# A change to a kernel

A Trainium2 kernel in raw Bass. Each change is traced through the code before it is run; then its result is given, and at the end why.

## The inputs

From the reference program:

~~~python
kernel_name = 'mk_adaln_attn_ffn_d1_seqx_r4_e9f8de'
~~~

The reference program's inputs, by name, type and shape:

~~~text
x: float32 [4, 512, 512]
cond_2048: float32 [4, 512]
L0_cond_coupling: float32 [512, 512]
L0_cond_bias: float32 [512]
L0_attn_Wqkv_w: float32 [1536, 512]
L0_attn_Wqkv_b: float32 [1536]
L0_cond2_ada_w: float32 [512, 3072]
L0_cond2_ada_b: float32 [3072]
L0_cond2_qkv_w: float32 [512, 6144]
L0_cond2_qkv_b: float32 [6144]
L0_cond2_out_w: float32 [2048, 512]
L0_cond2_out_b: float32 [512]
L0_cond2_ffn_w1: float32 [512, 2048]
L0_cond2_ffn_b1: float32 [2048]
L0_cond2_ffn_w2: float32 [2048, 512]
L0_cond2_ffn_b2: float32 [512]
L0_ffn_up_weight: float32 [2048, 512]
L0_ffn_down_weight: float32 [512, 2048]
L0_ffn_up_scale: float32 [2048]
L0_ffn_down_scale: float32 [512]
L0_ffn_output_scale: float32 [1]
~~~

## The kernel

This version passes the check below. Parts that the changes do not touch are left out, as marked.

~~~python
from contextlib import ExitStack
import numpy as np
import concourse.bass as bass
from concourse import mybir
F32 = mybir.dt.float32
F32R = mybir.dt.float32r
F16 = mybir.dt.float16
BF16 = mybir.dt.bfloat16
ALU = mybir.AluOpType
ACT = mybir.ActivationFunctionType
AX = mybir.AxisListType
P = 128
B, T, D = 4, 512, 512
C = D // P
TOK = B * T
TT = T // P
# ... lines 17 to 20 left out
HALVES = (slice(0, C // 2), slice(C // 2, C))
# ... lines 22 to 27 left out
class Count:
    def __init__(self, sem, start=0):
        self.sem, self.now = sem, start
    def inc(self, ins, by=1):
        ins.then_inc(self.sem, by)
        self.now += by
        return self.now
# ... lines 35 to 40 stand in the diff
def scan_phase(nc, io, x_dram, u_dram, swapped_dram, v_dram, ada_dram):
    sems = []
    with ExitStack() as ctx:
        def sb(n, s, d): return ctx.enter_context(nc.sbuf_tensor(n, s, d))
        def ps(n): return ctx.enter_context(nc.psum_tensor(n, [P, 512], F32))
        def sem(n):
            sems.append(nc.alloc_semaphore(n))
            return sems[-1]
# ... lines 49 to 52 left out
        rows = sb("rows", [P, 4, D], F32)
        coup = sb("coup", [P, C, D], F32)
        cond_rows = sb("cond_rows", [B, D], F32)
        wT = sb("wT", [P, 3, C, D], F32)
        w_hi = sb("w_hi", [P, 3, C, D], F16)
        w_lo = sb("w_lo", [P, 3, C, D], F16)
# ... lines 59 to 61 left out
        tanh_parts = sb("tanh_parts", [P, 2, C, B, 2], F16)
# ... lines 63 to 82 left out
        banks = [ps(f"bank{i}") for i in range(4)]
        ada_bank, fill_bank = ps("ada_bank"), ps("fill_bank")
        wq = wT[:, :, :, :].rearrange("p i c d -> p (i c d)").bitcast(F16).rearrange("p (a c n) -> p a c n", a=2, c=C)
# ... lines 86 to 92 stand in the diff
        ada_w = [xT[:, i, 0:ADA_PER, :].rearrange("p b t -> p (b t)").rearrange("p (k n) -> p k n", k=C) for i in range(ADA_SLOTS)]
        s_rows = [sem(f"s_rows{i}") for i in range(2)]
        s_coup, s_small, s_tr, s_ev, s_w, s_pre = [sem("s_" + n) for n in ("coup", "small", "tr", "ev", "w", "pre")]
        s_bias, s_drive, s_ones = sem("s_bias"), sem("s_drive"), sem("s_ones")
# ... lines 97 to 99 left out
        s_tf = sem("s_tf")
        s_tl = sem("s_tl")
        s_mm = sem("s_mm")
# ... lines 103 to 109 stand in the diff
        s_ada_w = [sem(f"s_ada_w{i}") for i in range(ADA_SLOTS)]
        s_wq = [sem(f"s_wq{i}") for i in range(4)]
        s_qk_bias, s_key, s_turned, s_free, s_whi, s_wlo = [sem("s_" + n) for n in ("qk_bias", "key", "turned", "free", "whi", "wlo")]
        s_hi, s_split, s_tail, s_group, s_u = [sem("s_" + n) for n in ("hi", "split", "tail", "group", "u_out")]
# ... lines 114 to 116 left out
        WT = 3 * D // P
        UNSCALE = 1.0 / (STATE_SCALE * TURN_SCALE)
        FREE_TURNS = 2 * WT
        STORES = 9 * C + 4
        def chunk_of(t):
            c, at = t // CHUNK, t % CHUNK - SPLIT_STEPS
            return c, at // 4 if c >= 1 and 0 <= at < 4 * GROUPS0 else None, at % 4
        @block.sync
        def _(sp):
# ... lines 126 to 133 left out
            def load_weights(m):
                if m >= 4:
                    sp.wait_ge(s_turned, m - 3)
# ... lines 137 to 140 left out
            with nc.allow_non_contiguous_dma(reason="bias values, once"):
                sp.dma_start(qk_bias[:, :], io["L0_attn_Wqkv_b"][0:2 * D].rearrange("(m p) -> p m", p=P)).then_inc(s_qk_bias, 16)
# ... lines 143 to 156 left out
            def store_qk(c, g):
                at = slice(c * CHUNK, (c + 1) * CHUNK)
                of = u_out[:, 2 * g:2 * g + 2, :].rearrange("p e (b t) -> p (e b) t", b=B)
                sp.dma_start(u_dram[:, 2 * g * B:(2 * g + 2) * B, at], of).then_inc(s_u, 16)
# ... lines 161 to 169 stand in the diff
                    store_qk(c, g)
                for pair in range(2):
                    store_v(c, pair)
# ... lines 173 to 176 left out
            for g in range(C):
                sp.wait_ge(s_free, done + 2 * g + 2)
                store_qk(CHUNKS - 1, g)
            for pair in range(2):
                sp.wait_ge(s_free, done + 2 * C + 2 * pair + 2)
                store_v(CHUNKS - 1, pair)
            sp.wait_ge(s_out, 16)
            sp.wait_ge(s_u, 16 * STORES * CHUNKS)
        @block.scalar
        def _(act):
# ... lines 187 to 193 left out
            for j in range(2 * PAIRS):
                b, i = j // TT, j % TT
                act.wait_ge(s_ev, 3 * C + j + 1)
                for c in range(C):
                    last = act.activation(drive[:, c, b, i * P:(i + 1) * P], xT[:, c, b, i * P:(i + 1) * P], ACT.Identity,
                                          bias=bias_s[:, c:c + 1], scale=SCALE)
                last.then_inc(s_drive, 1)
            def one_step(t, behind=None):
                for s in range(STAGES):
                    u = s % 2
                    for half, at in enumerate(HALVES):
                        act.wait_ge(s_q, t * 2 * STAGES + (2 * s + half + 1))
                        act.activation(tanh_parts[:, u, at, :, 0], ys[:, s, at, :, 2], ACT.Tanh, scale=1.0 / SCALE).then_inc(s_th, 1)
                        act.activation(tanh_full[:, u, at], ys[:, s, at, :, 2], ACT.Tanh, scale=1.0 / SCALE).then_inc(s_tf, 1)
                    if behind is not None:
# ... lines 209 to 211 left out
            def turned(m, s):
                half, of = s % 2, slice(s % 2 * 2 * P, s % 2 * 2 * P + 2 * P)
                if s < 2:
                    if s == 0:
                        act.wait_ge(s_turned, m + 1)
                        if m >= 2:
                            act.wait_ge(s_wlo, 2 * (m - 1))
                    act.activation(scaled[:, m % 2, of], fill_bank[:, of], ACT.Copy, scale=TURN_SCALE).then_inc(s_free, 1)
                else:
                    act.wait_ge(s_free, 2 * m + half + 1)
                    act.activation(wq[:, 0, 2 * half:2 * half + 2, m * P:(m + 1) * P], scaled[:, m % 2, of].rearrange("p (c n) -> p c n", c=2),
                                   ACT.Copy).then_inc(s_whi, 1)
            def take_qk(m, bank):
# ... lines 225 to 231 stand in the diff
                    act.wait_ge(s_u, 16 * STORES * (c - 1))
                if g < 2 * C:
                    take_qk(g, fill_bank)
# ... lines 235 to 237 left out
            for t in range(T):
# ... lines 239 to 243 left out
                if t == TURN_AT + 2 * WT:
                    act.wait_ge(s_qk_bias, 16)
                    act.activation(qk_bias[:, C:2 * C], qk_bias[:, C:2 * C], ACT.Copy, scale=KEY_SCALE).then_inc(s_key, 1)
                    act.wait_ge(s_key, 1)
                c, g, at = chunk_of(t)
                if g is not None and at == 3:
# ... lines 250 to 256 left out
            act.wait_ge(s_u, 16 * STORES * (CHUNKS - 1))
# ... lines 258 to 264 left out
        def _(pe):
# ... lines 266 to 286 left out
            pe.wait_ge(s_ones, 1)
# ... lines 288 to 296 left out
            def turn(m, c):
                if c == 0:
                    pe.wait_ge(s_wq[m % 4], 16 * (m // 4 + 1))
                    if m >= 1:
                        pe.wait_ge(s_free, 2 * m)
                last = pe.matmul(fill_bank[:, c * P:(c + 1) * P], rows[:, m % 4, c * P:(c + 1) * P], identity[:, :],
                                 is_transpose=True, start=(c == 0), stop=(c == C - 1), skip_group_check=True)
                if c == C - 1:
                    last.then_inc(s_turned, 1)
# ... lines 306 to 312 left out
            def behind(i, product, free):
                def of(s):
                    x = 4 * i + s
                    if x == 0:
                        pe.wait_ge(s_free, free)
# ... lines 318 to 379 left out
            for j in range(GROUPS0):
                if j >= 4:
                    pe.wait_ge(s_free, FREE_TURNS + GROUPS0 * (CHUNKS - 1) + j - 3)
                for x in range(12):
# ... lines 384 to 388 left out
                    else:
                        pair = (j - 2 * C) // 2
# ... lines 391 to 393 left out
        def _(v):
            v.memset(scratch[:, 0:4], 0.0).then_inc(s_pre, 1)
            v.wait_ge(s_small, 48)
            v.tensor_scalar(bias_s[:, :], bias_c[:, :], SHIFT_P, SCALE, ALU.subtract, ALU.mult).then_inc(s_bias, 1)
            for k in range(C):
                v.wait_ge(s_tr, k + 1)
                for i, gain in enumerate((H, 2 * H, H / 3)):
                    v.tensor_scalar(wT[:, i, k, :], banks[k][:, :], gain * SCALE, None, ALU.mult).then_inc(s_ev, 1)
# ... lines 402 to 404 left out
            v.tensor_tensor(w_lo[:, :, :, :], wT[:, :, :, :], w_hi[:, :, :, :], ALU.subtract).then_inc(s_w, 1)
# ... lines 406 to 415 left out
            v.tensor_scalar(p[:, :, :], condT[:, :, :], SHIFT_P, SCALE, ALU.subtract, ALU.mult).then_inc(s_p, 1)
            for i in range(4):
                last = v.memset(banks[i][:, 0:C // 2 * B * 3], 1.0)
            last.then_inc(s_ones, 1)
            v.tensor_scalar(ys[:, 0, :, :, 2], condT[:, :, :], SCALE, None, ALU.mult).then_inc(s_q, 2)
            v.wait_ge(s_q, 2)
            v.wait_ge(s_ones, 1)
# ... lines 423 to 434 left out
            def low_part(t, s, half):
                u, at = s % 2, HALVES[half]
                v.wait_ge(s_tf, t * 2 * STAGES + (2 * s + half + 1))
                v.tensor_tensor(tanh_parts[:, u, at, :, 1], tanh_full[:, u, at], tanh_parts[:, u, at, :, 0],
                                ALU.subtract).then_inc(s_tl, 1)
            def result(t, s, between=None):
                u, to = s % 2, (s + 1) % STAGES
                for half, at in enumerate(HALVES):
# ... lines 443 to 445 left out
                    v.tensor_tensor_scan(ys[:, to, at].rearrange("p c b n -> p (c b n)"), mix[:, at].rearrange("p c b n -> p (c b n)"),
                                         banks[2 * u + half][:, 0:C // 2 * B * 3], 0.0, ALU.mult, ALU.add).then_inc(s_q, 1)
# ... lines 448 to 509 left out
            def stage_3(t):
# ... lines 511 to 519 left out
                own("base", v.tensor_tensor(mix[:, :, :, 1], slope[:, :, :], known[:, 3], ALU.add))
# ... lines 521 to 533 left out
            for k in range(C):
                of, high, low = [trace[:, k, :, T + 1 - CHUNK:T + 1]] + [states[:, a, k, :].rearrange("p (b t) -> p b t", b=B) for a in (0, 1)]
                v.tensor_copy(high, of).then_inc(s_hi, 1)
                v.wait_ge(s_hi, C * (CHUNKS - 1) + k + 1)
                v.tensor_tensor(low, of, high, ALU.subtract).then_inc(s_tail, 1)
        @block.gpsimd
        def _(g):
            f = EPSILON * H / 3
            values = [1 - 4 * THIRD, H / 3, f, 2 * f, STATE_SCALE / SCALE]
            by_rest, by_third_h, by_f, by_two_f, by_state = [factors[:, i] for i in range(len(values))]
# ... lines 544 to 549 stand in the diff
            def tt(out, a, b, op):
                return g.tensor_tensor(out, a, b, op)
            def own(ins):
# ... lines 553 to 558 left out
            def weights_low(m, half):
                g.wait_ge(s_whi, 2 * m + half + 1)
                to = wq[:, :, 2 * half:2 * half + 2, m * P:(m + 1) * P]
                g.tensor_tensor(to[:, 1], scaled[:, m % 2, half * 2 * P:(half + 1) * 2 * P].rearrange("p (c n) -> p c n", c=2), to[:, 0],
                                ALU.subtract).then_inc(s_wlo, 1)
            def states_part(c, part, k):
                of = trace[:, k, :, (c - 1) * CHUNK + 1:c * CHUNK + 1]
                high, low = [states[:, a, k, :].rearrange("p (b t) -> p b t", b=B) for a in (0, 1)]
                if part == 0:
                    if k == 0 and c >= 2:
                        g.wait_ge(s_group, GROUPS0 * (c - 1))
                    g.tensor_copy(high, of).then_inc(s_hi, 1)
                else:
                    g.wait_ge(s_hi, C * (c - 1) + k + 1)
                    g.tensor_tensor(low, of, high, ALU.subtract).then_inc(s_split, 1)
            def one_step(t, at, behind=None):
                g.tensor_copy(drive_now[:, :, :], drive[:, :, :, bass.ds(at, 1)].rearrange("p c b o -> p c (b o)")).then_inc(s_now, 1)
                g.wait_ge(s_now, t + 1)
                g.wait_ge(s_p, t + 1)
                tt(net[:, :, :], drive_now[:, :, :], p[:, :, :], ALU.subtract).then_inc(s_net, 1)
                g.wait_ge(s_clip, t + 1)
                g.wait_ge(s_rate, t * 3 + 1)
                own(tt(gq[:, 0], q[:, :, :], by_rest, ALU.mult))
                g.wait_ge(s_net, t + 1)
                of_net = own(tt(gq[:, 1], net[:, :, :], by_third_h, ALU.mult))
                kept = own(tt(trace[:, :, :, bass.ds(at, 1)].rearrange("p c b o -> p c (b o)"), q[:, :, :], by_state, ALU.mult))
                after(of_net)
                tt(thirds[:, 0], gq[:, 0], gq[:, 1], ALU.add).then_inc(s_third, 1)
# ... lines 587 to 596 left out
                both = own(tt(gp[:, 3], gp[:, 2], gp[:, 0], ALU.add))
                after(both)
                tt(p_sum[:, :, :], gp[:, 3], p[:, :, :], ALU.add).then_inc(s_psum, 1)
# ... lines 600 to 614 left out
            plain(TURN_AT + 2 * WT + 4, CHUNK - TURN_AT - 2 * WT - 4)
            for c in range(1, CHUNKS):
                for i in range(SPLIT_STEPS):
                    if i % UNROLL == 0:
                        settle()
                    one_step(c * CHUNK + i, c * CHUNK + i, lambda: states_part(c, i // C, i % C))
                plain(c * CHUNK + SPLIT_STEPS, CHUNK - SPLIT_STEPS)
            g.wait_ge(s_clip, T + 1)
            tt(trace[:, :, :, T], q[:, :, :], by_state, ALU.mult).then_inc(s_trace, 1)
    nc.clear_and_free_semaphores(sems)
    nc.all_engine_barrier()
PARTS = (0, 1)
def product(pe, out, weight, activation, chunks):
    n = 0
    for k in range(chunks):
        for a, b in PRODUCTS:
# ... lines 631 to 641 stand in the diff
class Tile:
    def __init__(self, n):
        self.n, self.row, self.g, self.of_k = n, n // (2 * M0), n // 2 % M0, n % 2 == 1
# ... lines 645 to 650 stand in the diff
    if first % 3 == 0 and 0 <= first < ROUNDS:
        return TILES[2 * (first // 3)]
    first = k + 2
# ... lines 654 to 662 stand in the diff
        def sb(n, s, d=F32): return ctx.enter_context(nc.sbuf_tensor(n, s, d))
        def sem(n):
            sems.append(nc.alloc_semaphore(n))
            return sems[-1]
        def ps(n): return ctx.enter_context(nc.psum_tensor(n, [P, 512], F32))
        score_bank = [ps(f"m_scores{j}") for j in range(4)]
        turn_bank = [ps(f"m_turned{i}") for i in range(2)]
        out_bank = ps("m_out")
        identity = sb("ident2", [P, P])
        identity_h = sb("identity_h", [P, P], F16)
        mask = sb("mask", [P, P])
        mask_h = sb("mask_h", [P, P], F16)
        cos, sin = sb("cos", [P, T]), sb("sin", [P, T])
        v_bias = sb("v_bias", [P, C])
# ... lines 677 to 689 stand in the diff
        s_ident, s_const = sem("c_ident"), sem("c_const")
        s_half = sem("c_half")
# ... lines 692 to 700 stand in the diff
        use_of, uses = {}, 0
        for k in range(ROUNDS + 3):
            if 0 <= k - 1 < ROUNDS:
                for j in range(4):
                    use_of[k - 1, j] = uses
                    uses += 1
            if k >= 3 and (k - 3) % 12 == 11:
# ... lines 708 to 713 stand in the diff
            at = 0
            for i in ROUND_TILES[k % 3]:
                yield at, (i + 1) * P
                at += (i + 1) * P
        def out_columns(k, j, i):
            tiles = ROUND_TILES[k % 3]
            at = (j * len(tiles) + tiles.index(i)) * (DH0 + 1)
            return at, at + DH0 + 1
        @block.sync
        def _(sp):
            def load_tile(t):
                at = t.n % SLOTS
                if t.n >= SLOTS:
                    sp.wait_ge(s_ta, t.n - SLOTS + 1)
                    sp.wait_ge(s_tb, t.n - SLOTS + 1)
                sp.dma_start(u[:, at, :], u_dram[:, t.n % (2 * M0) * B + t.row, :]).then_inc(s_u[at], 16)
# ... lines 730 to 737 stand in the diff
                load_tile(t)
            load_v(0)
            load_x(0)
            for t in TILES[2:2 * M0]:
                load_tile(t)
            for row in range(B):
                if row + 1 < B:
# ... lines 745 to 751 stand in the diff
                    load_x(row + 1)
            sp.wait_ge(s_out, 16 * B)
        @block.gpsimd
        def _(g):
            g.dma_start(identity[:, :], io["const_identity"]).then_inc(s_ident, 16)
            g.dma_start(mask[:, :], io["const_mask"][:, 0:P]).then_inc(s_const, 16)
            g.dma_start(cos[:, :], io["const_cos"]).then_inc(s_const, 16)
# ... lines 759 to 769 stand in the diff
                    g.wait_ge(s_rot, t.n)
                g.tensor_tensor(turn_a[:, :], u[:, t.n % SLOTS, :], cos[:, :], ALU.mult).then_inc(s_ta, 1)
            def rotate_sum(t):
# ... lines 773 to 776 left out
                g.tensor_tensor(turned[:, :], turn_a[:, :], turn_b[:, :], ALU.add).then_inc(s_rot, 1)
            def rotated_low(t):
                g.wait_ge(s_rhi, t.n + 1)
                g.tensor_tensor(qk[1][:, t.m, :], turned[:, :], qk[0][:, t.m, :].bitcast(F32), ALU.subtract).then_inc(s_rlo, 1)
            for k in range(-AHEAD, ROUNDS):
                now, older = tile_at(k), tile_at(k - 1)
                if now:
                    rotate_first(now)
                if older:
                    rotated_low(older)
                if now:
                    rotate_sum(now)
        @block.tensor
        def _(pe):
            pe.wait_ge(s_ident, 16)
            def scores(k):
                g, tiles = k // 3 % M0, ROUND_TILES[k % 3]
                if k % 3 == 0:
                    pe.wait_ge(s_rlo, 2 * (k // 3) + 2)
                for j in range(4):
                    if k >= 1:
                        pe.wait_ge(s_exped, 4 * (k - 1) + j + 1)
                    for n, (at, wide) in enumerate(pieces(k)):
                        pe.matmul(score_bank[j][:, at + wide - P:at + wide], identity_h[:, :], mask_h[:, :], start=(n == 0), stop=False,
                                  skip_group_check=True)
                for (at, wide), i in zip(pieces(k), tiles):
                    for n, (a, b) in enumerate(PRODUCTS):
                        for j in range(4):
                            of = slice(DH0 * j, DH0 * j + DH0)
                            last = pe.matmul(score_bank[j][:, at:at + wide], qk[a][of, g, i * P:(i + 1) * P], qk[b][of, M0 + g, 0:wide],
                                             start=False, stop=(n == 2), skip_group_check=True)
                            if i == tiles[-1] and n == 2:
                                last.then_inc(s_scored, 1)
            def turn(k, j):
# ... lines 811 to 844 stand in the diff
                last.then_inc(s_turned, 1)
            pe.wait_ge(s_half, 1)
            for k in range(ROUNDS + 3):
                turning, valuing = 0 <= k - 1 < ROUNDS, 0 <= k - 2 < ROUNDS
                if k < ROUNDS:
# ... lines 850 to 857 left out
                        values(k - 2, j)
                if (k - 3) % 12 == 11 and k >= 3:
                    for c in range(C):
# ... lines 861 to 872 stand in the diff
                    act.wait_ge(s_scored, 4 * (12 * (t.row - 1) + 3 * t.g + 3))
                act.activation(qk[0][:, t.m, :], turned[:, :], ACT.Copy).then_inc(s_rhi, 1)
            def exps(k, j):
                act.wait_ge(s_peaked, 4 * k + j + 1)
                if k >= 2:
                    act.wait_ge(s_turned, use_of[k - 2, j] + 1)
# ... lines 879 to 902 stand in the diff
                v.wait_ge(s_scored, 4 * k + j + 1)
                for n, (at, wide) in enumerate(pieces(k)):
                    last = v.reduce_max(shift[:, j, n:n + 1], score_bank[j][:, at:at + wide], AX.X, negate=True)
                last.then_inc(s_peaked, 1)
            def rotate_second(t):
                v.wait_ge(s_swapped[t.n % SLOTS], 16 * (t.n // SLOTS + 1))
# ... lines 909 to 922 stand in the diff
                v.wait_ge(s_valued, k + 1)
                of = out_bank[:, 0:n * (DH0 + 1)].rearrange("p (n d) -> p n d", n=n)
                v.reciprocal(inverse[:, 0:n], of[:, :, DH0]).then_inc(s_inverse, 1)
                v.wait_ge(s_inverse, k + 1)
                if k >= 12:
                    v.wait_ge(s_turned, use_of["row", k // 12 - 1, C - 1] + 1)
                to = tokens[:, tiles[0]:tiles[-1] + 1, g * P:(g + 1) * P].rearrange("p i (j d) -> p j i d", j=4)
                v.tensor_tensor(to, of[:, :, 0:DH0].rearrange("p (j i) d -> p j i d", j=4),
                                inverse[:, 0:n].rearrange("p (j i o) -> p j i o", j=4, o=1).to_broadcast([P, 4, len(tiles), DH0]),
                                ALU.mult).then_inc(s_taken, 1)
            def add_row(row):
                v.wait_ge(s_x, 16 * (row + 1))
                for c in range(C):
# ... lines 936 to 959 stand in the diff
                    finish(k - 2)
    nc.clear_and_free_semaphores(sems)
    nc.all_engine_barrier()
ADA = 6 * D // P
# ... lines 964 to 967 left out
GROUP = 4
GROUPS = H1 // GROUP
INNER = H1 * DH1
# ... lines 971 to 974 left out
    def __init__(self, n, kind, a, b=0):
        self.n, self.kind, self.a, self.b = n, kind, a, b
class Plan:
    def __init__(self):
        self.all, self.slots, self.place = [], [], {}
        self.norms = [(1, 0, None), (1, 1, 0), (1, 2, 11), (2, 0, 19), (1, 3, 27), (2, 1, 35), (2, 2, 51), (2, 3, None)]
        self.lead = [self.add("mean", 0), self.add("var", 0), self.add("q", 0), self.add("k", 0)]
        self.weights = []
        for u in range(HEADS):
            g, r = u // GROUP, u % GROUP
            slot = {}
            if r < 2:
                for x, name in enumerate("AB"):
                    slot[name] = self.add("v", g, 2 * r + x)
                if r == 0:
                    self.weights.append(("v", g))
            elif g >= 1:
                for x, name in enumerate("AB"):
                    slot[name] = self.add("o", g - 1, 2 * (r - 2) + x)
# ... lines 994 to 1005 left out
        last = len(self.norms) - 1
# ... lines 1007 to 1013 left out
    def add(self, kind, a, b=0):
# ... lines 1015 to 1020 left out
def attention_phase(nc, io, xa_dram, ada_dram, n1_dram, n2_dram, base_dram):
    sems = []
    plan = Plan()
    with ExitStack() as ctx:
        def sb(n, s, d=F32): return ctx.enter_context(nc.sbuf_tensor("t_" + n, s, d))
        def ps(n): return ctx.enter_context(nc.psum_tensor("t_" + n, [P, 512], F32))
        def sem(n):
            sems.append(nc.alloc_semaphore("t_" + n))
            return sems[-1]
        score_bank, turn_bank = [ps(f"scores{i}") for i in range(2)], [ps(f"turned{i}") for i in range(2)]
        out_bank, bank = ps("out"), [ps(f"bank{i}") for i in range(3)]
# ... lines 1032 to 1043 left out
        val = [sb(f"v{p}", [P, 2, TT, GROUP * DH1], F32R) for p in PARTS]
        att = [sb(f"a{p}", [P, 2, GROUP, T], F32R) for p in PARTS]
        probs = sb("probs", [P, TT, T])
        pt = [sb(f"pt{p}", [P, TT, TT, P], F32R) for p in PARTS]
# ... lines 1048 to 1058 left out
        s_turned, s_high, s_low, s_valued, s_ahi, s_alo = [sem(n) for n in ("turned", "high", "low", "valued", "ahi", "alo")]
# ... lines 1060 to 1087 left out
        def _(sp):
# ... lines 1089 to 1094 left out
            def load_vo(w):
# ... lines 1096 to 1099 left out
                of = qkv_w[:, :, 2 * INNER + g * 512:2 * INNER + (g + 1) * 512] if kind == "v" else out_w[:, g * GROUP:(g + 1) * GROUP, :]
                sp.dma_start(raw_vo[:, :, :], of).then_inc(s_rvo, 16)
# ... lines 1102 to 1156 left out
        def _(g):
            def weights_low(h):
                for x in range(2):
                    g.wait_ge(s_qkhi, 2 * h + x + 1)
                    g.tensor_tensor(w_qk[1][:, x], raw_qk[:, x], w_qk[0][:, x].bitcast(F32), ALU.subtract).then_inc(s_qklo, 1)
            def weights_vo_low(w):
                g.wait_ge(s_vohi, w + 1)
                g.tensor_tensor(w_vo[1][:, :, :], raw_vo[:, :, :], w_vo[0][:, :, :].bitcast(F32), ALU.subtract).then_inc(s_volo, 1)
            weights_low(0)
            weights_vo_low(0)
            for u in range(HEADS):
# ... lines 1168 to 1172 left out
                for j in plan.steps(u, 0):
                    for c in range(C):
                        g.wait_ge(s_nxhi, C * j + c + 1)
                        g.tensor_tensor(parts[1][:, c, :], norm_source(j)[:, c, :], parts[0][:, c, :].bitcast(F32), ALU.subtract).then_inc(s_nxlo, 1)
                for j in plan.steps(u, 3):
                    for c in range(C):
                        g.wait_ge(s_nqhi, C * j + c + 1)
                        g.tensor_tensor(parts[1][:, c, :], src[:, c, :], parts[0][:, c, :].bitcast(F32), ALU.subtract).then_inc(s_nqlo, 1)
        @block.tensor
        def _(pe):
# ... lines 1183 to 1247 left out
            def turn(u, i):
# ... lines 1249 to 1254 left out
                last.then_inc(s_turned, 1)
            def values(u):
# ... lines 1257 to 1268 left out
                last.then_inc(s_valued, 1)
# ... lines 1270 to 1302 left out
        def _(act):
# ... lines 1304 to 1307 left out
            def weights_high(h):
                for x in range(2):
# ... lines 1310 to 1312 left out
                    act.activation(w_qk[0][:, x], raw_qk[:, x], ACT.Copy).then_inc(s_qkhi, 1)
            def weights_vo_high(w):
# ... lines 1315 to 1318 left out
                act.activation(w_vo[0][:, :, :], raw_vo[:, :, :], ACT.Copy).then_inc(s_vohi, 1)
            def take(unit):
                act.wait_ge(s_proj, unit.n + 1)
                of = bank[unit.n % 3]
                if unit.kind == "v":
                    if unit.a >= 2:
                        act.wait_ge(s_valued, GROUP * (unit.a - 1))
                    act.activation(val[0][:, unit.a % 2, unit.b, :], of[:, :], ACT.Copy).then_inc(s_uhi, 1)
# ... lines 1327 to 1330 left out
                act.activation((q_p, k_p)[x][0][:, :], of[:, :], ACT.Identity, bias=bias[:, x * H1 + unit.a % H1:x * H1 + unit.a % H1 + 1]).then_inc(s_uhi, 1)
            def high(u, i):
                act.wait_ge(s_turned, 4 * u + i + 1)
                if i == 0 and u >= 1:
                    act.wait_ge(s_valued, u)
                act.activation(pt[0][:, i], turn_bank[i % 2][:, :].rearrange("p (j t) -> p j t", j=TT), ACT.Copy).then_inc(s_high, 1)
            def exp(u, i):
                act.wait_ge(s_peaked, 2 * u + i // 2 + 1)
                if u >= 1:
                    act.wait_ge(s_turned, 4 * (u - 1) + i + 1)
                act.activation(probs[:, i, :], score_bank[i % 2][:, :], ACT.Exp, bias=shift[:, i:i + 1], scale=SCORE_SCALE,
                               accum_out=sums[:, i:i + 1]).then_inc(s_exped, 1)
            def att_high(u):
                group, h = u // GROUP, u % GROUP
                act.wait_ge(s_valued, u + 1)
# ... lines 1346 to 1349 left out
            def norm_high(j, c):
# ... lines 1351 to 1357 left out
                act.activation(parts[0][:, c, :], norm_source(j)[:, c, :], ACT.Copy).then_inc(s_nxhi, 1)
# ... lines 1359 to 1361 left out
            def norm_square_high(j, c):
                act.wait_ge(s_nsq, C * j + c + 1)
                act.wait_ge(s_cent, C * j + C)
                act.activation(parts[0][:, c, :], src[:, c, :], ACT.Copy).then_inc(s_nqhi, 1)
# ... lines 1366 to 1456 left out
        def _(v):
# ... lines 1458 to 1463 left out
            def take(unit):
                of = bank[unit.n % 3]
# ... lines 1466 to 1475 left out
                if unit.kind == "v":
                    v.tensor_tensor(val[1][:, unit.a % 2, unit.b, :], of[:, :], val[0][:, unit.a % 2, unit.b, :].bitcast(F32),
                                    ALU.subtract).then_inc(s_ulo, 1)
                    return
                x = 0 if unit.kind == "q" else 1
                hi, lo = [(q_p, k_p)[x][p][:, :] for p in PARTS]
                at = x * H1 + unit.a % H1
                v.scalar_tensor_tensor(out=lo, in0=of[:, :], scalar=bias[:, at:at + 1], in1=hi.bitcast(F32), op0=ALU.add,
                                       op1=ALU.subtract).then_inc(s_ulo, 1)
            def peaks(u, pair):
# ... lines 1486 to 1489 left out
                of = slice(2 * pair, 2 * pair + 2)
                v.tensor_scalar(shift[:, of], peak[:, of], -SCORE_SCALE, None, ALU.mult).then_inc(s_peaked, 1)
            def low(u, i):
                v.wait_ge(s_high, 4 * u + i + 1)
                v.tensor_tensor(pt[1][:, i], turn_bank[i % 2][:, :].rearrange("p (j t) -> p j t", j=TT), pt[0][:, i].bitcast(F32),
                                ALU.subtract).then_inc(s_low, 1)
            def normalise(u, pair):
                v.wait_ge(s_exped, 4 * u + 2 * pair + 2)
                of = slice(2 * pair, 2 * pair + 2)
                own(v.reciprocal(inverse[:, of], sums[:, of]))
                for i in (2 * pair, 2 * pair + 1):
                    v.tensor_scalar(probs[:, i, :], probs[:, i, :], inverse[:, i:i + 1], None, ALU.mult).then_inc(s_normed, 1)
            def att_low(u):
                group, h = u // GROUP, u % GROUP
                v.wait_ge(s_ahi, u + 1)
                v.scalar_tensor_tensor(out=att[1][:, group % 2, h, :], in0=out_bank[:, :], scalar=bias[:, 2 * H1 + u % H1:2 * H1 + u % H1 + 1],
                                       in1=att[0][:, group % 2, h, :].bitcast(F32), op0=ALU.add, op1=ALU.subtract).then_inc(s_alo, 1)
            def norm_low(j, c):
                v.wait_ge(s_nxhi, C * j + c + 1)
                v.tensor_tensor(parts[1][:, c, :], norm_source(j)[:, c, :], parts[0][:, c, :].bitcast(F32), ALU.subtract).then_inc(s_nxlo, 1)
            def norm_centre(j, c):
                if c == 0:
                    v.wait_ge(s_proj, plan.place["mean", j, 0].n + 1)
                v.tensor_tensor(centred[:, c, :], norm_source(j)[:, c, :], bank[plan.place["mean", j, 0].n % 3][:, :], ALU.subtract).then_inc(s_cent, 1)
            def norm_square_low(j, c):
                v.wait_ge(s_nqhi, C * j + c + 1)
                v.tensor_tensor(parts[1][:, c, :], src[:, c, :], parts[0][:, c, :].bitcast(F32), ALU.subtract).then_inc(s_nqlo, 1)
            def norm_root_start(j):
# ... lines 1518 to 1521 left out
                v.tensor_scalar(var[:, :], bank[unit.n % 3][:, :], LN_EPS, None, ALU.add).then_inc(s_nvar, 1)
# ... lines 1523 to 1525 left out
            def norm_root_end(j):
# ... lines 1527 to 1529 left out
                v.scalar_tensor_tensor(out=rstd[:, :], in0=var[:, :], scalar=1.5, in1=inv[:, :], op0=ALU.add, op1=ALU.mult).then_inc(s_rstd, 1)
            def norm_scale(j, c):
# ... lines 1532 to 1534 left out
                v.scalar_tensor_tensor(out=centred[:, c, :], in0=centred[:, c, :], scalar=one_plus[:, kind - 1, c, row:row + 1], in1=rstd[:, :],
                                       op0=ALU.mult, op1=ALU.mult).then_inc(s_nscaled, 1)
            def norm_out_low(j, c):
# ... lines 1538 to 1540 left out
                v.scalar_tensor_tensor(out=norm_out(j)[1][:, c, :], in0=centred[:, c, :], scalar=ada[:, at, row:row + 1],
                                       in1=norm_out(j)[0][:, c, :].bitcast(F32), op0=ALU.add, op1=ALU.subtract).then_inc(s_nolo, 1)
            v.memset(mean_f[:, :], 1.0 / D).then_inc(s_mean_f, 1)
# ... lines 1544 to 1630 left out
def ffn_phase(nc, io, sign, parts_dram, ada_dram, base_dram, result):
    with ExitStack() as ctx:
        tag = "b_" if sign else "g_"
        def sb(n, s, d=F32): return ctx.enter_context(nc.sbuf_tensor(tag + n, s, d))
        def sem(n): return ctx.enter_context(nc.semaphore(tag + n))
# ... lines 1636 to 1675 left out
        def part(p, n):
# ... lines 1677 to 1816 left out
        def _(act):
            def ready(n):
                act.wait_ge(s_raw[n % RAW], 16 * (n // RAW + 1))
                act.activation(part(0, n), raw[:, n % RAW], ACT.Copy).then_inc(s_whi, 1)
# ... lines 1821 to 1826 left out
            def x_high(b):
# ... lines 1828 to 1830 left out
                act.activation(x_p[0][:, b % 2], x32[:, b % 2], ACT.Copy).then_inc(s_xhi, 1)
# ... lines 1832 to 1841 left out
            for g in range(B * HT):
# ... lines 1843 to 1846 left out
                if sign:
                    act.activation(h[:, g % 2, :], hb[g % 2][:, :], ACT.Relu, scale=per_hidden[:, j:j + 1]).then_inc(s_act, 1)
# ... lines 1849 to 1856 left out
                act.activation(h_p[0][:, g % 2, :], h[:, g % 2, :], ACT.Copy).then_inc(s_hhi, 1)
# ... lines 1858 to 1866 left out
        def _(v):
            def weight_low(n):
                v.wait_ge(s_whi, n + 1)
                v.tensor_tensor(part(1, n), raw[:, n % RAW], part(0, n).bitcast(F32), ALU.subtract).then_inc(s_wlo, 1)
            def x_low(b):
                v.wait_ge(s_xhi, b + 1)
                v.tensor_tensor(x_p[1][:, b % 2], x32[:, b % 2], x_p[0][:, b % 2].bitcast(F32), ALU.subtract).then_inc(s_xlo, 1)
            def hidden_low(g):
                v.wait_ge(s_hhi, g + 1)
                v.tensor_tensor(h_p[1][:, g % 2, :], h[:, g % 2, :], h_p[0][:, g % 2, :].bitcast(F32), ALU.subtract).then_inc(s_hlo, 1)
            def finish(b):
                v.wait_ge(s_base, 16 * (b + 1))
                for m in range(C):
# ... lines 1880 to 1882 left out
                    v.scalar_tensor_tensor(out=(final if sign else base)[:, m, :], in0=acc[m][:, :], scalar=gate[:, m, b:b + 1],
                                           in1=base[:, m, :], op0=ALU.mult, op1=ALU.add).then_inc(s_done, 1)
# ... lines 1885 to 1919 left out
def constants():
    half = DH0 // 2
    inv = (np.float32(1.0) / np.float32(10000.0) ** (np.arange(0, DH0, 2, dtype=np.float32) / np.float32(DH0))).astype(np.float32)
    freqs = np.outer(np.arange(T, dtype=np.float32), inv).astype(np.float32)
    lane = np.arange(P) % DH0
    cos = np.cos(freqs).astype(np.float32).T[lane % half]
    sin = np.sin(freqs).astype(np.float32).T[lane % half] * np.where(lane < half, -1.0, 1.0).astype(np.float32)[:, None]
    mask = np.where(np.arange(T)[None, :] > np.arange(P)[:, None], NEG_INF, 0.0).astype(np.float32)
    return {"const_identity": np.eye(P, dtype=np.float32), "const_cos": np.ascontiguousarray(cos),
            "const_sin": np.ascontiguousarray(sin), "const_mask": mask}
def program(nc, io, out):
# ... lines 1931 to 1937 stand in the diff
    scan_phase(nc, io, x_dram, u_dram, swapped_dram, v_dram, ada_dram)
    causal_phase(nc, io, x_dram, u_dram, swapped_dram, v_dram, xa_dram)
    attention_phase(nc, io, xa_dram, ada_dram, n1, n2, x3_base)
    ffn_phase(nc, io, False, n2, ada_dram, x3_base, x3_dram)
    ffn_phase(nc, io, True, [x3_dram], None, xa_dram, out)
def kernel(**inputs):
# ... lines 1944 to 1949 left out
    for name, a in host.items():
        arrays[name + "_dram"] = a
        io[name] = nc.dram_tensor(name + "_dram", a.shape, mybir.dt.from_np(a.dtype), kind="ExternalInput").ap()
    out = nc.dram_tensor("out_dram", (B, T, D), F32, kind="ExternalOutput").ap()
    program(nc, io, out)
    return run_bass_kernel_spmd(nc, [arrays], core_ids=[0]).results[0]["out_dram"]
~~~

## The check

Each version is built for the chip and then run in the instruction-level simulator with its race detector on. The run must end, and the outputs must be finite and agree with the reference within bounds. A version can fail by a data race, a semaphore race, a deadlock, NaN or inf, wrong values, a read of memory that it has not written, or a refusal by the build. The simulator fills memory that was never written with NaN and refuses most reads of bytes that still belong to an earlier tile. The race detector takes semaphore waits and drains, with what follows from them, as order. Queue order serves between TensorE's matmuls and transposes, except in the row-tile case below; on another engine it does not order a compute instruction's write after an earlier compute instruction's read, whatever the distance. It also counts as data races, when nothing orders them, two engines on one PSUM bank and 32-partition quadrant, reads included; two matmuls from different row tiles of one tiling mode into one bank and quadrant; and two Pool instructions in which different Q7 cores both read or both write the same 16 partitions, the cores being counted from each operand's start partition. A wait on an engine's compute instruction covers its earlier compute instructions. Most reads of SBUF or PSUM bytes last written under another tensor's name are refused, padding included.

## Change 1, to the kernel above

~~~diff
--- before.py
+++ after.py
@@ -35,6 +35,7 @@
 ADA_AT, ADA_PER, ADA_SLOTS = 32, 3, 4
 TURN_AT, CHUNK, SPLIT_STEPS, GROUPS0 = 8, 64, 8, 12
 CHUNKS = T // CHUNK
+H0, DH0 = 16, 32
 STATE_SCALE, TURN_SCALE = 64.0, 256.0
 PRODUCTS = ((0, 0), (0, 1), (1, 0))
 KEY_SCALE = float(1.0 / np.sqrt(D // 16))
@@ -86,7 +87,7 @@
         scaled = sb("scaled", [P, 2, D], F32)
         states = sb("states", [P, 2, C, B * CHUNK], F16)
         u_out = sb("u_out", [P, 2 * C, B * CHUNK], F32)
-        v_out = sb("v_out", [P, 2, D], F32)
+        v_out = sb("v_out", [P, 2, H0, DH0 + 1], F32)
         qk_bias = sb("qk_bias", [P, 2 * C], F32)
         ada = sb("ada", [P, ADA, B], F32)
         ada_bias = sb("ada_bias", [P, ADA], F32)
@@ -103,7 +104,7 @@
         s_rate = sem("s_rate")
         s_net, s_third, s_psum, s_p = sem("s_net"), sem("s_third"), sem("s_psum"), sem("s_p")
         s_dve, s_pool = sem("s_dve"), sem("s_pool")
-        s_now, s_factors = sem("s_now"), sem("s_factors")
+        s_now, s_factors, s_v_ones = sem("s_now"), sem("s_factors"), sem("s_v_ones")
         s_trace = sem("s_trace")
         s_table, s_out = sem("s_table"), sem("s_out")
         s_x_out, s_ada_bias, s_ada, s_ada_done = sem("s_x_out"), sem("s_ada_bias"), sem("s_ada"), sem("s_ada_done")
@@ -161,9 +162,10 @@
                 for i in range(8):
                     to = 16 * (i ^ 1)
                     sp.dma_start(swapped_dram[to:to + 16, 2 * g * B:(2 * g + 2) * B, at], of[16 * i:16 * i + 16]).then_inc(s_u, 16)
+            sp.wait_ge(s_v_ones, 1)
             def store_v(c, pair):
                 for b in range(2):
-                    sp.dma_start(v_dram[2 * pair + b, c * CHUNK:(c + 1) * CHUNK, :], v_out[CHUNK * b:CHUNK * b + CHUNK, pair, :]).then_inc(s_u, 16)
+                    sp.dma_start(v_dram[2 * pair + b, c * CHUNK:(c + 1) * CHUNK, :], v_out[CHUNK * b:CHUNK * b + CHUNK, pair].rearrange("p h n -> p (h n)")).then_inc(s_u, 16)
             for c in range(CHUNKS - 1):
                 sp.wait_ge(s_free, FREE_TURNS + GROUPS0 * (c + 1))
                 for g in range(C):
@@ -225,7 +227,9 @@
                 act.activation(u_out[:, m % C * 2 + m // C, :], bank[:, 0:B * CHUNK], ACT.Identity, bias=qk_bias[:, m:m + 1],
                                scale=UNSCALE if m < C else UNSCALE * KEY_SCALE).then_inc(s_free, 1)
             def take_v(pair, n, bank):
-                act.activation(v_out[:, pair, n * 2 * P:(n + 1) * 2 * P], bank[:, 0:2 * P], ACT.Copy, scale=UNSCALE).then_inc(s_free, 1)
+                heads = slice(n * H0 // 2, (n + 1) * H0 // 2)
+                act.activation(v_out[:, pair, heads, 0:DH0], bank[:, 0:2 * P].rearrange("p (h n) -> p h n", n=DH0), ACT.Copy,
+                               scale=UNSCALE).then_inc(s_free, 1)
             def take(c, g):
                 act.wait_ge(s_group, GROUPS0 * (c - 1) + g + 1)
                 if g == 0 and c >= 2:
@@ -544,6 +548,7 @@
             for i, value in enumerate(values):
                 last = g.memset(factors[:, i], value)
             last.then_inc(s_factors, 1)
+            g.memset(v_out[:, :, :, DH0], 1.0).then_inc(s_v_ones, 1)
             g.wait_ge(s_factors, 1)
             g.wait_ge(s_drive, 2 * PAIRS)
             n = 0
@@ -631,11 +636,8 @@
             last = pe.matmul(out, weight(a, k), activation(b, k), start=(n == 0), stop=(n == 3 * chunks - 1))
             n += 1
     return last
-H0, DH0 = 16, 32
 M0 = D // P
 NEG_INF = -10000.0
-PT_SCALE = 8192.0
-V_SCALE = 64.0
 ROUND_TILES = ((0, 1), (2,), (3,))
 ROUND_BLOCKS = [[(i, j) for i in tiles for j in range(i + 1)] for tiles in ROUND_TILES]
 ROUNDS = B * M0 * 3
@@ -645,6 +647,7 @@
         self.m = M0 + self.g if self.of_k else self.g
 AHEAD = 4
 SLOTS = 4
+ACT_HEADS = 3
 TILES = [Tile(n) for n in range(2 * M0 * B)]
 def tile_at(k):
     first = k + 3
@@ -654,9 +657,6 @@
     if first % 3 == 0 and 0 <= first < ROUNDS:
         return TILES[2 * (first // 3) + 1]
     return None
-def value_at(k):
-    row, tile = (k + AHEAD) // 12, (k + AHEAD) % 12
-    return (row, tile) if tile < TT and 0 <= row < B else None
 def causal_phase(nc, io, x_dram, u_dram, swapped_dram, v_dram, xa_dram):
     sems = []
     with ExitStack() as ctx:
@@ -677,13 +677,11 @@
         xb = sb("xb", [P, C, T])
         u = sb("u", [P, SLOTS, T])
         swapped = sb("swapped", [P, SLOTS, T])
-        v_in = sb("v_in", [P, 2, TT, D])
+        val = sb("val", [P, 2, TT, H0, DH0 + 1])
         turn_a, turn_b, turned = [sb(n, [P, T]) for n in ("turn_a", "turn_b", "turned")]
         qk = [sb(f"qk_{p}", [P, 2 * M0, T], F32R) for p in ("hi", "lo")]
-        val_hi = sb("val_hi", [P, 2, TT, H0, DH0 + 1], F16)
-        val_lo = sb("val_lo", [P, 2, TT, H0, DH0], F16)
         probs = sb("probs", [P, 2, 4, T])
-        pt = [sb(f"pt_{p}", [P, 2, 4, T], F16) for p in ("hi", "lo")]
+        pt = sb("pt", [P, 2, 4, T])
         inverse = sb("inverse", [P, 8])
         shift = sb("shift", [P, 4, 2])
         tokens = sb("o_tokens", [P, TT, D])
@@ -692,9 +690,8 @@
         s_u, s_swapped = [[sem(f"c_{n}{i}") for i in range(SLOTS)] for n in ("u", "sw")]
         s_v = [sem(f"c_v{i}") for i in range(2)]
         s_ta, s_tb, s_rot, s_rhi, s_rlo = [sem("c_" + n) for n in ("ta", "tb", "rot", "rhi", "rlo")]
-        s_vhi, s_vlo, s_ones = [sem("c_" + n) for n in ("vhi", "vlo", "ones")]
         s_scored, s_peaked, s_exped = sem("c_scored"), sem("c_peaked"), sem("c_exped")
-        s_turned, s_high, s_freed = sem("c_turned"), sem("c_high"), sem("c_freed")
+        s_turned, s_freed_act, s_freed_dve = sem("c_turned"), sem("c_freed_act"), sem("c_freed_dve")
         s_valued, s_inverse, s_taken = sem("c_valued"), sem("c_inverse"), sem("c_taken")
         s_x, s_out = sem("c_x"), sem("c_out")
         block = ctx.enter_context(nc.Block())
@@ -708,6 +705,14 @@
                 for c in range(C):
                     use_of["row", (k - 3) // 12, c] = uses
                     uses += 1
+        freed, by_act, by_dve = [], 0, 0
+        for head in use_of:
+            if head[0] != "row" and head[1] < ACT_HEADS:
+                by_act += 1
+                freed.append((s_freed_act, by_act))
+            else:
+                by_dve += 1
+                freed.append((s_freed_dve, by_dve))
         def width(k):
             return len(ROUND_BLOCKS[k % 3]) * P
         def pieces(k):
@@ -730,8 +735,9 @@
                 sp.dma_start(swapped[:, at, :], swapped_dram[:, t.n % (2 * M0) * B + t.row, :]).then_inc(s_swapped[at], 16)
             def load_v(row):
                 if row >= 2:
-                    sp.wait_ge(s_vlo, TT * (row - 1))
-                sp.dma_start(v_in[:, row % 2], v_dram[row].rearrange("(i p) d -> p i d", p=P)).then_inc(s_v[row % 2], 16)
+                    sp.wait_ge(s_valued, 12 * (row - 1))
+                sp.dma_start(val[:, row % 2].rearrange("p i h n -> p i (h n)"),
+                             v_dram[row].rearrange("(i p) d -> p i d", p=P)).then_inc(s_v[row % 2], 16)
             def load_x(row):
                 sp.dma_start(xb[:, :, :], x_dram[:, :, row, :]).then_inc(s_x, 16)
             for t in TILES[0:2]:
@@ -745,7 +751,7 @@
                     load_v(row + 1)
                     for t in TILES[2 * M0 * (row + 1):2 * M0 * (row + 2)]:
                         load_tile(t)
-                sp.wait_ge(s_freed, use_of["row", row, C - 1] + 1)
+                sp.wait_ge(*freed[use_of["row", row, C - 1]])
                 sp.dma_start(xa_dram[:, :, row, :], xb[:, :, :]).then_inc(s_out, 16)
                 if row + 1 < B:
                     sp.wait_ge(s_out, 16 * (row + 1))
@@ -759,11 +765,6 @@
             g.dma_start(sin[:, :], io["const_sin"]).then_inc(s_const, 16)
             with nc.allow_non_contiguous_dma(reason="512 bias values, once"):
                 g.dma_start(v_bias[:, :], io["L0_attn_Wqkv_b"][2 * D:3 * D].rearrange("(m p) -> p m", p=P)).then_inc(s_const, 16)
-            for row in range(2):
-                for i in range(TT):
-                    last = g.memset(val_hi[:, row, i, :, DH0], V_SCALE)
-            last.then_inc(s_ones, 1)
-            g.wait_ge(s_const, 64)
             def rotate_first(t):
                 g.wait_ge(s_u[t.n % SLOTS], 16 * (t.n // SLOTS + 1))
                 if t.n >= 1:
@@ -811,34 +812,30 @@
                 use = use_of[k, j]
                 pe.wait_ge(s_exped, 4 * k + j + 1)
                 if use >= 2:
-                    pe.wait_ge(s_freed, use - 1)
+                    pe.wait_ge(*freed[use - 2])
                 for x in range(len(ROUND_BLOCKS[k % 3])):
                     last = pe.matmul(turn_bank[use % 2][:, x * P:(x + 1) * P], probs[:, k % 2, j, x * P:(x + 1) * P], identity[:, :], is_transpose=True,
                                      start=(x == 0), stop=(x == len(ROUND_BLOCKS[k % 3]) - 1), skip_group_check=True)
                 last.then_inc(s_turned, 1)
             def values(k, j):
                 row, h = k // 12, k // 3 % M0 * 4 + j
-                pe.wait_ge(s_freed, use_of[k, j] + 1)
+                pe.wait_ge(*freed[use_of[k, j]])
                 if j == 0:
                     if k >= 1:
                         pe.wait_ge(s_taken, k)
-                    pe.wait_ge(s_vlo, row * TT + ROUND_TILES[k % 3][-1] + 1)
-                    pe.wait_ge(s_ones, 1)
+                    pe.wait_ge(s_v[row % 2], 16 * (row // 2 + 1))
                 blocks = ROUND_BLOCKS[k % 3]
                 for x, (i, s) in enumerate(blocks):
                     low, high = out_columns(k, j, i)
-                    of = [part[:, k % 2, j, x * P:(x + 1) * P] for part in pt]
-                    for n, (weight, value) in enumerate(((0, val_hi), (0, val_lo), (1, val_hi))):
-                        last = pe.matmul(out_bank[:, low:high if value is val_hi else high - 1], of[weight], value[:, row % 2, s, h],
-                                         start=(j == 0 and x == 0 and n == 0), stop=(j == 3 and x == len(blocks) - 1 and n == 2),
-                                         skip_group_check=True)
+                    last = pe.matmul(out_bank[:, low:high], pt[:, k % 2, j, x * P:(x + 1) * P], val[:, row % 2, s, h],
+                                     start=(j == 0 and x == 0), stop=(j == 3 and x == len(blocks) - 1), skip_group_check=True)
                 if j == 3:
                     last.then_inc(s_valued, 1)
             def turn_back(row, c):
                 use = use_of["row", row, c]
                 if c == 0:
                     pe.wait_ge(s_taken, (row + 1) * 12)
-                pe.wait_ge(s_freed, use - 1)
+                pe.wait_ge(*freed[use - 2])
                 for i in range(TT):
                     last = pe.matmul(turn_bank[use % 2][:, i * P:(i + 1) * P], tokens[:, i, c * P:(c + 1) * P], identity[:, :],
                                      is_transpose=True, start=(i == 0), stop=(i == TT - 1), skip_group_check=True)
@@ -861,12 +858,6 @@
                         turn_back((k - 3) // 12, c)
         @block.scalar
         def _(act):
-            def values_high(row, tile):
-                act.wait_ge(s_v[row % 2], 16 * (row // 2 + 1))
-                if row >= 2:
-                    act.wait_ge(s_valued, 12 * (row - 1))
-                act.activation(val_hi[:, row % 2, tile, :, 0:DH0], v_in[:, row % 2, tile, :].rearrange("p (h n) -> p h n", h=H0),
-                               ACT.Copy, scale=V_SCALE).then_inc(s_vhi, 1)
             def rotated_high(t):
                 act.wait_ge(s_rot, t.n + 1)
                 if t.row >= 1:
@@ -879,24 +870,20 @@
                 for n, (at, wide) in enumerate(pieces(k)):
                     last = act.activation(probs[:, k % 2, j, at:at + wide], score_bank[j][:, at:at + wide], ACT.Exp, bias=shift[:, j, n:n + 1])
                 last.then_inc(s_exped, 1)
-            def high(k, j):
+            def copied(k, j):
                 act.wait_ge(s_turned, use_of[k, j] + 1)
                 if j == 0 and k >= 2:
                     act.wait_ge(s_valued, k - 1)
-                act.activation(pt[0][:, k % 2, j, 0:width(k)], turn_bank[use_of[k, j] % 2][:, 0:width(k)], ACT.Copy,
-                               scale=PT_SCALE).then_inc(s_high, 1)
-            act.wait_ge(s_ones, 1)
+                act.activation(pt[:, k % 2, j, 0:width(k)], turn_bank[use_of[k, j] % 2][:, 0:width(k)], ACT.Copy).then_inc(s_freed_act, 1)
             for k in range(-AHEAD, ROUNDS + 3):
-                value, older = value_at(k), tile_at(k - 1)
-                if value:
-                    values_high(*value)
+                older = tile_at(k - 1)
                 if older:
                     rotated_high(older)
                 for j in range(4):
                     if 0 <= k < ROUNDS:
                         exps(k, j)
-                    if 0 <= k - 1 < ROUNDS:
-                        high(k - 1, j)
+                    if 0 <= k - 1 < ROUNDS and j < ACT_HEADS:
+                        copied(k - 1, j)
         @block.vector
         def _(v):
             def peaks(k, j):
@@ -909,14 +896,11 @@
                 if t.n >= 1:
                     v.wait_ge(s_rot, t.n)
                 v.tensor_tensor(turn_b[:, :], swapped[:, t.n % SLOTS, :], sin[:, :], ALU.mult).then_inc(s_tb, 1)
-            def values_low(row, tile):
-                v.wait_ge(s_vhi, row * TT + tile + 1)
-                v.scalar_tensor_tensor(out=val_lo[:, row % 2, tile], in0=v_in[:, row % 2, tile, :].rearrange("p (h n) -> p h n", h=H0),
-                                       scalar=V_SCALE, in1=val_hi[:, row % 2, tile, :, 0:DH0], op0=ALU.mult, op1=ALU.subtract).then_inc(s_vlo, 1)
-            def low(k, j):
-                v.wait_ge(s_high, 4 * k + j + 1)
-                v.scalar_tensor_tensor(out=pt[1][:, k % 2, j, 0:width(k)], in0=turn_bank[use_of[k, j] % 2][:, 0:width(k)], scalar=PT_SCALE,
-                                       in1=pt[0][:, k % 2, j, 0:width(k)], op0=ALU.mult, op1=ALU.subtract).then_inc(s_freed, 1)
+            def copied(k, j):
+                v.wait_ge(s_turned, use_of[k, j] + 1)
+                if k >= 2:
+                    v.wait_ge(s_valued, k - 1)
+                v.tensor_copy(pt[:, k % 2, j, 0:width(k)], turn_bank[use_of[k, j] % 2][:, 0:width(k)]).then_inc(s_freed_dve, 1)
             def finish(k):
                 tiles, g = ROUND_TILES[k % 3], k // 3 % M0
                 n = 4 * len(tiles)
@@ -936,24 +920,21 @@
                     use = use_of["row", row, c]
                     v.wait_ge(s_turned, use + 1)
                     v.scalar_tensor_tensor(out=xb[:, c, :], in0=turn_bank[use % 2][:, :], scalar=v_bias[:, c:c + 1], in1=xb[:, c, :],
-                                           op0=ALU.add, op1=ALU.add).then_inc(s_freed, 1)
+                                           op0=ALU.add, op1=ALU.add).then_inc(s_freed_dve, 1)
             v.wait_ge(s_ident, 16)
             v.wait_ge(s_const, 64)
             v.tensor_copy(identity_h[:, :], identity[:, :])
             v.tensor_copy(mask_h[:, :], mask[:, :]).then_inc(s_half, 1)
             for k in range(-AHEAD, ROUNDS + 3):
-                now, value = tile_at(k), value_at(k)
+                now = tile_at(k)
                 for j in range(4):
                     if 0 <= k < ROUNDS:
                         peaks(k, j)
                     if j == 1 and now:
                         rotate_second(now)
-                    if j == 1 and value:
-                        values_low(*value)
-                    if j >= 1 and 0 <= k - 1 < ROUNDS:
-                        low(k - 1, j - 1)
                 if 0 <= k - 1 < ROUNDS:
-                    low(k - 1, 3)
+                    for j in range(ACT_HEADS, 4):
+                        copied(k - 1, j)
                 if k >= 3 and (k - 3) % 12 == 11:
                     add_row((k - 3) // 12)
                 if 0 <= k - 2 < ROUNDS:
@@ -1931,7 +1912,7 @@
     def dram(name, dt=F32): return nc.dram_tensor(name, (P, C, B, T), dt, kind="Internal").ap()
     x_dram, xa_dram, x3_base, x3_dram = [dram(n) for n in ("x_t", "xa_t", "x3b_t", "x3_t")]
     u_dram, swapped_dram = [nc.dram_tensor(n, (P, 2 * C * B, T), F32, kind="Internal").ap() for n in ("u_t", "swapped_t")]
-    v_dram = nc.dram_tensor("v_t", (B, T, D), F32, kind="Internal").ap()
+    v_dram = nc.dram_tensor("v_t", (B, T, H0 * (DH0 + 1)), F32, kind="Internal").ap()
     n1 = [dram(f"n1_{p}") for p in PARTS]
     n2 = [dram(f"n2_{p}") for p in PARTS]
     ada_dram = nc.dram_tensor("ada_t", (P, ADA, B), F32, kind="Internal").ap()
~~~

### Trace

1. The hunks, in order.
- H0, DH0 move to the file head.
- `v_out` becomes `[P, 2, H0, DH0 + 1]` F32 in the scan phase; semaphore `s_v_ones` is new.
- SP gains `sp.wait_ge(s_v_ones, 1)`; `store_v` sends 528 columns.
- ScalarE `take_v` writes columns 0:32 of each head; Pool sets column 32 with a memset.
- `PT_SCALE`, `V_SCALE`, `value_at` go; `ACT_HEADS = 3` comes.
- `val` and `pt` in F32 replace `v_in`, `val_hi`, `val_lo` and the F16 pair `pt`.
- `s_vhi`, `s_vlo`, `s_ones`, `s_high`, `s_freed` go; `s_freed_act`, `s_freed_dve` and the list `freed` come.
- SP `load_v` writes `val` directly; the `xa_dram` store waits on `freed`.
- Causal Pool loses the `val_hi` memsets, their increment and `g.wait_ge(s_const, 64)`.
- PE `turn`, `values` and `turn_back` wait through `freed`; `values` issues one fp32 matmul per block.
- ScalarE and VectorE each get `copied`; ScalarE takes heads 0 to 2, VectorE head 3.
- `v_dram` becomes `(B, T, 528)`.

2. Are all bytes of `v_out` written before a store? Column 32 comes from `g.memset(v_out[:, :, :, DH0], 1.0).then_inc(s_v_ones, 1)`, and SP waits for 1 before any `store_v`. Columns 0:32 come from `take_v`: n=0 gives heads 0 to 8, n=1 gives heads 8 to 16, each 8 × 32 = 256 elements against `bank[:, 0:2 * P]`. ScalarE never writes column 32 and Pool writes it once, before waiting on `s_factors`, so neither overwrites the other. The memset touches SBUF only, and its neighbour memsets write `factors`. Closed.

3. Do the store shapes agree? `v_out[64b:64b+64, pair]` flattens to 64 × 528, and the `v_dram` slice is 64 × 528. Each call still makes two DMAs, so `STORES = 9 * C + 4` is unchanged: 36 for q/k and 4 for v. Closed.

4. Does the `val` load replace a slot too early? For row 2, slot 0, SP waits `s_valued` ≥ 12, which is rounds 0 to 11, all of row 0. Row 3 waits for 24, all of row 1. Readers wait `s_v[row % 2]` for 16 in rows 0 and 1 and for 32 in rows 2 and 3. Two loads of one parity are never in flight together, so the full 16 is meaningful in the sense of the Trainium skill's DMA page. The destination `p i (h n)` is 128 × 4 × 528, matching the source. Closed.

5. Does `freed` follow the use numbers? `use_of` is filled in rising `uses`, so position equals use. Uses 0, 1, 2 give `(s_freed_act, 1..3)` and use 3 gives `(s_freed_dve, 1)`. Uses 4 to 6 give act 4 to 6, and use 7 gives dve 2. After round 11 (uses 44 to 47) head 3 makes dve 12. At k=14 round 13's heads take uses 52 to 55, then the row entries 56 to 59: dve 14 for use 55, then 15 to 18. VectorE at k=14 runs `copied(13, 3)` and then `add_row(0)`, the same order. Closed.

6. Can PE and a copier meet in a turn bank? `turn` for use n waits for `freed[n - 2]`, the previous occupant of bank n % 2. ScalarE reading use 2 in bank 0 and VectorE reading use 3 in bank 1 touch different banks. Use 4 (bank 0) waits for act 3, and use 5 (bank 1) waits for dve 1. Closed.

7. Is `pt` protected? `copied(k, j)` at k ≥ 2 needs `s_valued` ≥ k − 1, the values of round k − 2, on both engines. ScalarE waits at j=0 and its heads 1 and 2 follow in its stream; VectorE waits itself. PE `values` waits for each head's own `freed`. Closed.

8. Is there a cycle? In trip k=5, ScalarE does `exps(5, j)` then `copied(4, j)`. VectorE does four peaks and then `copied(4, 3)`, which needs `turn(4, 3)` and values of round 2. `turn(4, 3)` needs dependency act use 17 (j=1), available after `exps(5, 1)`. The peaks of round 5 depend only on scores 5. Values of round 2 need `s_taken` 2, given by `finish(1)` at k=3. Lines 850 to 857 are left out, so the exact PE interleave is not visible; the printed waits show no cycle.

9. Are the new operands legal and right in value? `pt` and `val` are both F32, K=128, output `high - low` = 33 columns; tiles 0 and 1 make 8 × 33 = 264 columns, one bank. One `start` clears the bank's bits and later groups overwrite at clear bits, as the Trainium skill's PSUM page describes. Unscaled probabilities and an unscaled ones column cancel in `finish`. VectorE reads only one PSUM input in `tensor_copy`. Closed. Causal SBUF shrinks; the scan grows by 128 bytes.

10. Which waits left with the removed Pool block? The `s_ones` wait served only `val_hi`. The other is `g.wait_ge(s_const, 64)`. Pool itself issues `g.dma_start(cos[:, :], io["const_cos"]).then_inc(s_const, 16)`, then proceeds straight into the definitions and the loop from k = −4. Who orders that DMA before the read of `cos`?

11. At k=−4, `first` is −1 in the printed branch and the second is −2, so no tile. At k=−3, `first` is 0 and the tile is `TILES[0]`. `rotate_first` waits only `s_u[0]` ≥ 16, because t.n = 0 skips `s_rot`. Then `g.tensor_tensor(turn_a[:, :], u[:, t.n % SLOTS, :], cos[:, :], ALU.mult)` reads `cos`.

12. Could `s_u[0]` bring the order indirectly? It is incremented by SP's load of `u`, and `load_tile(TILES[0])` has no wait on `s_const`. Could issue from the same queue serve? Pool only starts the DMA; the Trainium skill's DMA page gives the completion semaphore as the ordering, and the data moves asynchronously on the DMA engines. VectorE's `v.wait_ge(s_const, 64)` precedes its own reads of `sin`, but nothing from VectorE precedes Pool's first multiply. Later tiles wait `s_rot`, which comes only after this first read. The read of `cos` for tile 0 is therefore unordered with its DMA write.

13. Ranking: the missing order on `cos` holds on every schedule as a race. Stale or unwritten bytes there are a timing-dependent consequence. Nothing else found in steps 2 to 9 competes. The forecast is a data race between the `cos` load and Pool's first `rotate_first`.

Verdict before the run: it fails with a data race (chance of passing: 4 in 100).

### Result

The version read memory that it had not written, or went out of bounds.

~~~text
RuntimeError: Attempt to read data for sbuf tensor cos (id: 51) accessed memory that's potentially conflicting with
  - xT (line 45, 
~~~

## Trying a fix

Steps 10 to 12 found this fault: Pool's first `rotate_first` reads `cos` with no wait on `s_const`. The message, cut after `xT (line 45,`, names `cos` (id: 51) and says its bytes conflict with `xT`, the scan phase's tensor. The deleted `g.wait_ge(s_const, 64)` has to return.

~~~diff
--- before.py
+++ after.py
@@ -766,4 +766,5 @@
             with nc.allow_non_contiguous_dma(reason="512 bias values, once"):
                 g.dma_start(v_bias[:, :], io["L0_attn_Wqkv_b"][2 * D:3 * D].rearrange("(m p) -> p m", p=P)).then_inc(s_const, 16)
+            g.wait_ge(s_const, 64)
             def rotate_first(t):
                 g.wait_ge(s_u[t.n % SLOTS], 16 * (t.n // SLOTS + 1))
~~~

Four loads raise `s_const` by 16 each, so 64 means that `cos` has landed before any Pool multiply. The loads are issued before the wait and depend on nothing later, so no cycle arises. The remaining risk is a second fault behind the first: the split `freed` counts, the padded `val` load, or the fp32 matmuls with 33 columns. The trace closes these, but lines 850 to 857 are not visible. Chance of passing: 85 in 100.

The patched version passed the check.

The pass confirms that one restored wait clears the reported read; it does not prove each of the change's hunks on its own, and the patched version was not run on a chip. The patch cures the fault. 64 is the full count of four loads on one semaphore, so Pool's first multiply also waits for mask, `sin` and `v_bias`, as it did before the change. Apart from the deletion of that wait, no part of the change is given up, and no other printed place needs mending.

## Why change 1 failed

Two rules decide the case: the check refuses most reads of bytes last written under another tensor's name, and, from the Trainium skill's DMA page, only the full completion count shows that data has landed. Before the change the same wait protected the read, although it stood beside the `val_hi` memsets that the diff removed. A chip would be exposed as well: `cos` could be stale there and give wrong rotated values (not run).

The trace in hindsight. Steps 10 to 12 reached the right line and the right read. Step 13 chose the wrong outcome, where the run reported a read of bytes that the version had not written: "The forecast is a data race between the `cos` load and Pool's first `rotate_first`." It did not ask what occupied the address or which load would land sooner.

The printed code left the other outcome open. `xT` and the other scan buffers are released when that phase's `ExitStack` closes, so `cos` can lie on bytes written under another name. SP loads `TILES[0:2]` first, while Pool queues identity and mask before `cos`. That made an early read possible, though the exact finishing times and the precedence between the two reports are not settled by the printed code.

The counts in steps 4, 5, 8 and 9 hold on recount. The trace named no second fault, and the patched version's pass showed none.

To carry over. When a deleted block carries a wait that sits beside unrelated work, list every later read on that engine of each buffer whose loads the wait covered, and see whether another wait, on that engine or through another one, still orders the load before the read. Where a late load targets reused SBUF, also ask which tensor's bytes an early read would find.
